# A change to a kernel

A Trainium2 kernel in raw Bass. Each change is traced through the code before it is run; then its result is given, and at the end why.

## The inputs

The reference program's inputs, by name, type and shape:

~~~text
x: float32 [4, 256, 256]
ctx_1024: float32 [4, 256, 128]
L0_xattn_in_proj_w: float32 [256, 128]
L0_xattn_conv_w: float32 [256, 4]
L0_xattn_conv_b: float32 [256]
L0_xattn_x_proj_w: float32 [40, 256]
L0_xattn_dt_proj_w: float32 [256, 8]
L0_xattn_dt_proj_b: float32 [256]
L0_xattn_A_log: float32 [256, 16]
L0_xattn_D: float32 [256]
L0_ffn_w_gate: float32 [1024, 256]
L0_ffn_w_up: float32 [1024, 256]
L0_ffn_w_down: float32 [256, 1024]
L1_xattn_in_proj_w: float32 [256, 128]
L1_xattn_conv_w: float32 [256, 1, 4]
L1_xattn_conv_b: float32 [256]
L1_xattn_x_proj_w: float32 [40, 256]
L1_xattn_dt_proj_w: float32 [256, 8]
L1_xattn_dt_proj_b: float32 [256]
L1_xattn_A_log: float32 [256, 16]
L1_xattn_D: float32 [256]
L1_ffn_gate_w: float32 [256, 8]
L1_ffn_w1: float32 [8, 256, 176]
L1_ffn_w3: float32 [8, 256, 176]
L1_ffn_w2: float32 [8, 176, 256]
~~~

## The kernel

This version passes the check below.

~~~python
import numpy as np
import concourse.bass as bass
from concourse import mybir
from contextlib import ExitStack
P = 128
B, L, DX = 4, 256, 256
TOK = B * L
CH = 512
NB = CH // L
NCH = TOK // CH
TT = CH // P
DM, DI, DS, DR, DC = 128, 256, 16, 8, 4
HV = DI // P
EB = P // DS
BH = P // EB
BP = HV * BH
NPASS = 2 * NCH
NBLK = NPASS * BP
KX = DX // P
HID = 1024
NE, EI = 8, 176
MOE = NE * EI
EPS = 1e-5
NPART = 3
PADW = DC - 1 + L
LEAD = 4
NDA, NHB = 5, 9
SUMLAG = 7
def tiles_of(p):
    return HID // P if p < NCH else MOE // P
def first_tile(p):
    return sum(tiles_of(i) for i in range(p))
def schedule():
    at = {}
    def put(slot, *step):
        at.setdefault(slot, []).append(step)
    for p in range(NPASS):
        s = BP * (p - 1)
        put(s - 12, "project", p)
        put(s - 10, "pad", p)
        for k in range(DC):
            put(s - 8 + k, "tap", p, k)
        put(s - 3, "conv_silu", p)
        for i in range(3):
            put(s - 1 + i, "project_bc", p, i)
            put(s + 1 + i, "keep_bc", p, i)
        put(s + 4, "project_dt", p)
        put(s + 6, "dt_bias", p)
        put(s + 7, "dt_abs", p)
        put(s + 8, "dt_exp", p)
        put(s + 9, "dt_ln", p)
        put(s + 11, "round_up", p)
        for h, k in ((0, s + 12), (1, s + 14)):
            put(k, "lost", p, h)
            put(k + 1 + h, "log_sum", p, h)
            put(k + 2 + 2 * h, "delta", p, h)
            put(k + 4 + 2 * h, "delta_u", p, h)
        for (q, h), k in zip(((0, 0), (1, 0), (0, 1), (1, 1)), (s + 15, s + 17, s + 19, s + 21)):
            put(k, "hi", p, q, h)
            put(k + 2, "rest", p, q, h)
            put(k + 3, "mid", p, q, h)
            put(k + 5, "lo", p, q, h)
        s = BP * p
        put(s + 10, "gate_stats", p)
        put(s + 11, "gate_aggr", p)
        put(s + 12, "gate_rstd", p)
        put(s + 14, "gate_shift", p)
        put(s + 15, "gate_silu", p)
        s = BP * (p + 1)
        moe = p >= NCH
        put(s + 7, "turn_y", p)
        put(s + 8, "add_y", p)
        put(s + 9, "ffn_stats", p)
        put(s + 10, "ffn_aggr", p)
        put(s + 11, "ffn_rstd", p)
        put(s + 13, "ffn_norm", p)
        put(s + 14, "turn_x", p)
        put(s + 15, "keep_xt", p)
        n = tiles_of(p)
        for i in range(2 * n):
            k = s + 17 + i
            put(k, "gate" if i % 2 == 0 else "up", p, i // 2)
            if i % 2 == 0:
                put(k + 1, "tanh", p, i // 2)
                put(k + 1, "silu", p, i // 2)
            else:
                put(k + 1, "hidden", p, i // 2)
        k = s + 17 + 2 * n + 1
        if moe:
            put(s + 17, "route", p)
            put(s + 18, "top2", p)
            put(s + 20, "route_exp", p)
            put(s + 22, "route_w", p)
            put(s + 24, "turn_w", p)
            put(s + 25, "keep_w", p)
            for t in range(n):
                j = s + max(27 + t, 20 + 2 * t)
                put(j, "weight", p, t)
                put(j + 1, "weigh", p, t)
            k = s + 20 + 2 * n
        for t in range(TT):
            put(k + t + t // 2, "down", p, t)
        put(k + 2, "add_down", p, 0)
        put(k + 5, "add_down", p, 1)
    return at
AT = schedule()
SLOTS = range(min(AT), max(AT) + 1)
def bank_uses():
    uses = []
    for slot in SLOTS:
        for step in AT.get(slot, []):
            kind, p = step[0], step[1]
            if kind in ("project", "project_dt", "turn_y", "turn_x"):
                uses += [(kind, p, i) for i in range(2)]
            elif kind in ("project_bc", "route", "turn_w", "gate", "up", "weight"):
                uses.append(step)
            elif kind == "down" and step[2] % 2 == 0:
                uses.append(("down", p, step[2] // 2))
    return {u: (n % 3, n // 3) for n, u in enumerate(uses)}
USE = bank_uses()
def build(nc, x, ctx_t, in_proj_t, channel, x_proj_t, dt_proj_t, a_log, w_gate_t, w_up_t, w_down_t,
          route_w, w1_t, w3_t, w2_t, sel_spread, sel_sum, perm, ident, sel_weight, small, out):
    f32, bf16, u32 = mybir.dt.float32, mybir.dt.bfloat16, mybir.dt.uint32
    ALU, ACT = mybir.AluOpType, mybir.ActivationFunctionType
    ctx = ExitStack()
    with ctx:
        def sb(name, shape, dt=f32):
            return ctx.enter_context(nc.sbuf_tensor(name, shape, dt))
        def sem(name):
            return ctx.enter_context(nc.semaphore(name))
        xs = sb("xs", [P, TOK // P, DX])
        ctxt = sb("ctxt", [P, TOK])
        inp = sb("inp", [P, 2, HV, P])
        chan = sb("chan", [P, 2, HV, 7])
        xpr = sb("xpr", [P, 2, HV, DR + 2 * DS])
        dtp = sb("dtp", [DR, 2, HV, P])
        alog = sb("alog", [P, 2, BP])
        wa, wb, wc = sb("wa", [P, KX * MOE]), sb("wb", [P, KX * MOE]), sb("wc", [P, MOE // P, DX])
        wg, wu = (w[:, 0:KX * HID].rearrange("p (k n) -> p k n", k=KX) for w in (wa, wb))
        w1, w3 = (w[:].rearrange("p (k n) -> p k n", k=KX) for w in (wa, wb))
        rw = sb("rw", [P, KX, NE])
        hid = sb("hid", [P, MOE // P, CH])
        sels32 = hid[0:NPART * 32, 4, :].rearrange("p (j n) -> p j n", j=4)
        selw32 = hid[0:NPART * NE, 0:3, :].rearrange("p a n -> p (a n)")[:, 0:MOE]
        sely = sb("sely", [P, 4, 32])
        prm = sb("prm", [P, P])
        idn = sb("idn", [P, P])
        sml = sb("sml", [P, NE + TT])
        sels = sb("sels", [NPART * 32, 4, P], bf16)
        selw = sb("selw", [NPART * NE, MOE], bf16)
        aneg = sb("aneg", [P, 2, BP])
        xbc = sb("xbc", [P, 2, HV, 2, EB, DS])
        dperm = sb("dperm", [P, 2, HV, P])
        xpad = sb("xpad", [P, HV, NB, PADW])
        conv = sb("conv", [P, HV, NB, L])
        u = sb("u", [P, 2, HV, CH])
        brep = sb("brep", [P, 2, CH])
        crep = sb("crep", [P, 2, CH])
        dtlo = sb("dtlo", [DR, CH])
        dtv = conv[:].rearrange("p h b l -> p (h b l)")
        dtt = sb("dtt", [P, HV * CH])
        dtl = sb("dtl", [P, HV * CH])
        dta = sb("dta", [P, HV * CH])
        val = sb("val", [P, 2, HV, CH])
        parts = sb("parts", [P, NPART, 2, HV, CH], bf16)
        stack = sb("stack", [NPART * 32, HV, 2, 4, CH], bf16)
        da = sb("da", [P, NDA, NB, L])
        hst = sb("hst", [P, NHB, CH])
        sz = sb("sz", [P, HV, CH])
        bns = [sb(f"bns{i}", [P, TT, 6]) for i in range(2)]
        mv = [sb(f"mv{i}", [P, TT, 2]) for i in range(2)]
        ve = [sb(f"ve{i}", [P, TT]) for i in range(2)]
        rstd = [sb(f"rstd{i}", [P, TT]) for i in range(2)]
        shift = sb("shift", [P, TT])
        xn = sb("xn", [P, TT, DX])
        xnt = sb("xnt", [P, KX, CH])
        th = sb("th", [P, 2, CH])
        lg = sb("lg", [P, TT, NE])
        top = sb("top", [P, TT, NE])
        tix = sb("tix", [P, TT, NE], u32)
        tif = sb("tif", [P, TT, 2])
        d21 = sb("d21", [P, TT])
        e21 = sb("e21", [P, TT])
        s21 = sb("s21", [P, TT])
        p1 = sb("p1", [P, TT])
        p2 = sb("p2", [P, TT])
        m1 = sb("m1", [P, TT, NE])
        m2 = sb("m2", [P, TT, NE])
        wtok = sb("wtok", [P, TT, NE])
        whb = sb("whb", [P, TT, NPART, NE], bf16)
        wr = sb("wr", [P, TT, 2, NE])
        wprt = sb("wprt", [P, TT, NPART, NE])
        wts = sb("wts", [NPART * NE, CH], bf16)
        def bank(name):
            return ctx.enter_context(nc.psum_tensor(name, [P, CH], f32))
        dps = [bank(f"dps{i}") for i in range(2)]
        ups = [bank(f"ups{i}") for i in range(2)]
        yps = bank("yps")
        gen = [bank(f"gen{i}") for i in range(3)]
        in_ctx, in_sel, in_x, in_ffn, in_moe, in_w = (sem(n) for n in (
            "in_ctx", "in_sel", "in_x", "in_ffn", "in_moe", "in_w"))
        consts_made, a_exp, a_made = sem("consts_made"), sem("a_exp"), sem("a_made")
        zeroed = sem("zeroed")
        bank_full = [sem(f"bank_full{i}") for i in range(3)]
        bank_read = [sem(f"bank_read{i}") for i in range(3)]
        tapped, u_ready = sem("tapped"), sem("u_ready")
        abs_ready, exp_ready, ln_ready, rounded, lost_ready, log_summed = (sem(n) for n in (
            "abs_ready", "exp_ready", "ln_ready", "rounded", "lost_ready", "log_summed"))
        delta_ready, delta_u_ready = sem("delta_ready"), sem("delta_u_ready")
        hi_ready, rest_ready, mid_ready, lo_ready = (sem(n) for n in (
            "hi_ready", "rest_ready", "mid_ready", "lo_ready"))
        stacked = [sem(f"stacked{h}") for h in range(HV)]
        delta_spread, decayed, u_spread, weighted, scanned, c_weighted, y_summed, y_gated = (sem(n) for n in (
            "delta_spread", "decayed", "u_spread", "weighted", "scanned", "c_weighted", "y_summed", "y_gated"))
        stats_made, aggregated, var_ready, rstd_ready = (
            [sem(f"{n}_{norm}") for norm in ("gate", "ffn")]
            for n in ("stats_made", "aggregated", "var_ready", "rstd_ready"))
        gate_shift, gate_ready, ffn_normed, tanh_ready = (sem(n) for n in (
            "gate_shift", "gate_ready", "ffn_normed", "tanh_ready"))
        routed, route_expd, weights_made = (sem(n) for n in ("routed", "route_expd", "weights_made"))
        stored = sem("stored")
        act_step, dve_step, pool_step = sem("act_step"), sem("dve_step"), sem("pool_step")
        block = ctx.enter_context(nc.Block())
        NIN = {"ctx": 5, "sel": 4, "x": 1, "ffn": 3, "moe": 4}
        def full(eng, use):
            b, n = USE[use]
            eng.wait_ge(bank_full[b], n + 1)
            return gen[b]
        def free(ins, use):
            ins.then_inc(bank_read[USE[use][0]], 1)
        def wait_read(eng, use):
            b, n = USE[use]
            eng.wait_ge(bank_read[b], n + 1)
        def tile_use(kind, n):
            p = max(i for i in range(NPASS) if first_tile(i) <= n)
            return kind, p, n - first_tile(p)
        def order(p, q, h):
            return 4 * p + 2 * h + q + 1
        def stack_parts(sync, p, h):
            sync.wait_ge(hi_ready, order(p, 1, h))
            sync.wait_ge(mid_ready, order(p, 1, h))
            sync.wait_ge(lo_ready, order(p, 1, h))
            if p >= 1:
                sync.wait_ge(delta_spread, BP * (p - 1) + BH * (h + 1))
                sync.wait_ge(u_spread, BP * (p - 1) + BH * (h + 1))
            for k in range(NPART):
                for s in range(4):
                    sync.dma_start(stack[32 * k:32 * k + 32, h, :, s, :],
                                   parts[32 * s:32 * s + 32, k, :, h, :]).then_inc(stacked[h], 16)
        @block.sync
        def _(sync):
            sync.dma_start(ctxt[:], ctx_t).then_inc(in_ctx, 16)
            sync.dma_start(inp[:], in_proj_t).then_inc(in_ctx, 16)
            sync.dma_start(chan[:], channel).then_inc(in_ctx, 16)
            sync.dma_start(xpr[:], x_proj_t).then_inc(in_ctx, 16)
            sync.dma_start(dtp[:], dt_proj_t).then_inc(in_ctx, 16)
            sync.dma_start(alog[:], a_log).then_inc(in_sel, 16)
            sync.dma_start(sels32, sel_spread).then_inc(in_sel, 16)
            sync.dma_start(sely[:], sel_sum).then_inc(in_sel, 16)
            sync.dma_start(prm[:], perm).then_inc(in_sel, 16)
            sync.dma_start(xs[:], x).then_inc(in_x, 16)
            sync.dma_start(idn[:], ident).then_inc(in_moe, 16)
            sync.dma_start(sml[:], small).then_inc(in_moe, 16)
            sync.dma_start(selw32, sel_weight).then_inc(in_moe, 16)
            sync.dma_start(rw[:], route_w).then_inc(in_moe, 16)
            sync.dma_start(wg, w_gate_t).then_inc(in_ffn, 16)
            sync.dma_start(wu, w_up_t).then_inc(in_ffn, 16)
            sync.dma_start(wc[:, 0:HID // P, :], w_down_t).then_inc(in_ffn, 16)
            for p in range(NPASS):
                for h in range(HV):
                    if p == NPASS - 1 and h == 1:
                        for w, to, use in ((w1_t, w1, ("gate", NCH - 1, HID // P - 1)),
                                           (w3_t, w3, ("up", NCH - 1, HID // P - 1)),
                                           (w2_t, wc[:], ("down", NCH - 1, 1))):
                            full(sync, use)
                            sync.dma_start(to, w).then_inc(in_w, 16)
                    stack_parts(sync, p, h)
            for c in range(NCH):
                for i in range(2):
                    p = NCH + c
                    wait_read(sync, ("down", p, i))
                    t = TT * c + 2 * i
                    sync.dma_start(out[:, t:t + 2, :], xs[:, t:t + 2, :]).then_inc(stored, 16)
            sync.wait_ge(stored, 16 * 2 * NCH)
        @block.tensor
        def _(pe):
            def claim(use):
                b, n = USE[use]
                if n >= 1:
                    pe.wait_ge(bank_read[b], n)
                return gen[b]
            def done(ins, use):
                ins.then_inc(bank_full[USE[use][0]], 1)
            def project(p):
                lay, c = divmod(p, NCH)
                if p == 0:
                    pe.wait_ge(in_ctx, 16 * NIN["ctx"])
                for h in range(HV):
                    ps = claim(("project", p, h))
                    done(nc.tensor.matmul(ps[:], inp[:, lay, h, :], ctxt[:, c * CH:(c + 1) * CH],
                                          start=True, stop=True), ("project", p, h))
            def project_bc(p, i):
                lay = p // NCH
                if i == 0:
                    pe.wait_ge(u_ready, 2 * (p + 1))
                    if p == 0:
                        pe.wait_ge(consts_made, 1)
                ps = claim(("project_bc", p, i))
                for h in range(HV):
                    lhs = xbc[:, lay, h, i].rearrange("p c n -> p (c n)") if i < 2 else xpr[:, lay, h, 0:DR]
                    o = ps[:] if i < 2 else ps[0:DR, :]
                    last = nc.tensor.matmul(o, lhs, u[:, p % 2, h, :], start=(h == 0), stop=(h == HV - 1))
                done(last, ("project_bc", p, i))
            def project_dt(p):
                lay = p // NCH
                wait_read(pe, ("project_bc", p, 2))
                for h in range(HV):
                    ps = claim(("project_dt", p, h))
                    done(nc.tensor.matmul(ps[:], dtp[:, lay, h, :], dtlo[:], start=True, stop=True),
                         ("project_dt", p, h))
            def spread(k, quantity, banks, ready):
                p, b = divmod(k, BP)
                h, i = divmod(b, BH)
                s, j = divmod(i, 4)
                if i == 0:
                    pe.wait_ge(stacked[h], 16 * 4 * NPART * (p + 1))
                nc.tensor.matmul(banks[k % 2][:], sels[:, j, :], stack[:, h, quantity, s, :],
                                 start=True, stop=True).then_inc(ready, 1)
            def delta_block(k):
                if k >= 2:
                    pe.wait_ge(decayed, k - 1)
                spread(k, 0, dps, delta_spread)
            def u_block(k):
                if k >= 2:
                    pe.wait_ge(scanned, k - 1)
                spread(k, 1, ups, u_spread)
            def sum_batch(m):
                half = m // 4
                p, h = divmod(half, HV)
                s = m % 4
                if s == 0:
                    if half >= 1:
                        pe.wait_ge(y_gated, half)
                    if m == 0:
                        pe.wait_ge(consts_made, 2)
                    nc.tensor.matmul(yps[:], dperm[:, p // NCH, h, :], u[:, p % 2, h, :],
                                     start=True, stop=False, skip_group_check=True)
                pe.wait_ge(c_weighted, 4 * m + 4)
                for j in range(4):
                    last = nc.tensor.matmul(yps[32 * j:32 * j + 32, :], sely[:, s, :], hst[:, (4 * m + j) % NHB, :],
                                            start=False, stop=(s == 3), skip_group_check=True)
                last.then_inc(y_summed, 1)
            def turn_y(p):
                if p == 0:
                    pe.wait_ge(in_moe, 16 * NIN["moe"])
                pe.wait_ge(y_gated, 2 * (p + 1))
                for i in range(2):
                    ps = claim(("turn_y", p, i))
                    for t in range(2):
                        for h in range(HV):
                            last = nc.tensor.transpose(ps[:, t * DX + h * P:t * DX + (h + 1) * P],
                                                       sz[:, h, (2 * i + t) * P:(2 * i + t + 1) * P], idn[:])
                    done(last, ("turn_y", p, i))
            def turn_x(p):
                pe.wait_ge(ffn_normed, p + 1)
                for k in range(KX):
                    ps = claim(("turn_x", p, k))
                    for t in range(TT):
                        last = nc.tensor.transpose(ps[:, t * P:(t + 1) * P], xn[:, t, k * P:(k + 1) * P], idn[:])
                    done(last, ("turn_x", p, k))
            def route(p):
                for k in range(KX):
                    wait_read(pe, ("turn_x", p, k))
                ps = claim(("route", p))
                for t in range(TT):
                    for k in range(KX):
                        last = nc.tensor.matmul(ps[:, t * NE:(t + 1) * NE], xnt[:, k, t * P:(t + 1) * P],
                                                rw[:, k, :], start=(k == 0), stop=(k == KX - 1))
                done(last, ("route", p))
            def turn_w(p):
                pe.wait_ge(weights_made, p - NCH + 1)
                ps = claim(("turn_w", p))
                for t in range(TT):
                    last = nc.tensor.transpose(ps[0:NPART * NE, t * P:(t + 1) * P],
                                               wprt[:, t].rearrange("p k e -> p (k e)"), idn[:])
                done(last, ("turn_w", p))
            def gate_or_up(p, t, which):
                if which == "gate" and t == 0:
                    for k in range(KX):
                        wait_read(pe, ("turn_x", p, k))
                    if p == 0:
                        pe.wait_ge(in_ffn, 16 * NIN["ffn"])
                    if p == NCH:
                        pe.wait_ge(in_w, 16 * 3)
                w = ((wg, wu) if p < NCH else (w1, w3))[which == "up"]
                ps = claim((which, p, t))
                for k in range(KX):
                    last = nc.tensor.matmul(ps[:], w[:, k, t * P:(t + 1) * P], xnt[:, k, :],
                                            start=(k == 0), stop=(k == KX - 1))
                done(last, (which, p, t))
            def weight(p, t):
                if t == 0:
                    wait_read(pe, ("turn_w", p))
                ps = claim(("weight", p, t))
                done(nc.tensor.matmul(ps[:], selw[:, t * P:(t + 1) * P], wts[:], start=True, stop=True),
                     ("weight", p, t))
            def down(p, t):
                n = tiles_of(p)
                i, o = divmod(t, 2)
                if o == 0:
                    ps = claim(("down", p, i))
                    wait_read(pe, ("up" if p < NCH else "weight", p, n - 1))
                else:
                    ps = gen[USE[("down", p, i)][0]]
                for k in range(n):
                    last = nc.tensor.matmul(ps[:, o * DX:(o + 1) * DX], hid[:, k, t * P:(t + 1) * P],
                                            wc[:, k, :], start=(k == 0), stop=(k == n - 1))
                if o == 1:
                    done(last, ("down", p, i))
            for slot in SLOTS:
                if 0 <= slot + LEAD < NBLK:
                    delta_block(slot + LEAD)
                if 0 <= slot + 2 < NBLK:
                    u_block(slot + 2)
                m, r = divmod(slot - SUMLAG, 4)
                if r == 0 and 0 <= m < NBLK // 4:
                    sum_batch(m)
                for kind, p, *at in AT.get(slot, []):
                    if kind == "project":
                        project(p)
                    elif kind == "project_bc":
                        project_bc(p, at[0])
                    elif kind == "project_dt":
                        project_dt(p)
                    elif kind == "turn_y":
                        turn_y(p)
                    elif kind == "turn_x":
                        turn_x(p)
                    elif kind == "route":
                        route(p)
                    elif kind == "turn_w":
                        turn_w(p)
                    elif kind == "gate":
                        gate_or_up(p, at[0], "gate")
                    elif kind == "up":
                        gate_or_up(p, at[0], "up")
                    elif kind == "weight":
                        weight(p, at[0])
                    elif kind == "down":
                        down(p, at[0])
        @block.scalar
        def _(act):
            steps = [0]
            def then(ins):
                steps[0] += 1
                ins.then_inc(act_step, 1)
                act.wait_ge(act_step, steps[0])
            def pad(p):
                if p == 0:
                    act.wait_ge(zeroed, 1)
                for h in range(HV):
                    ps = full(act, ("project", p, h))
                    if p >= 1:
                        act.wait_ge(tapped, DC * HV * p)
                    ins = nc.scalar.activation(xpad[:, h, :, DC - 1:], ps[:].rearrange("p (b l) -> p b l", b=NB),
                                               ACT.Copy)
                    free(ins, ("project", p, h))
            def conv_silu(p):
                lay = p // NCH
                if p >= 2:
                    act.wait_ge(y_summed, 8 * (p - 2) + 5)
                for h in range(HV):
                    act.wait_ge(tapped, DC * HV * p + HV * (DC - 1) + h + 1)
                    nc.scalar.activation(u[:, p % 2, h, :], conv[:, h].rearrange("p b l -> p (b l)"), ACT.Silu,
                                         bias=chan[:, lay, h, 4:5]).then_inc(u_ready, 1)
            def keep_bc(p, i):
                if p >= 2 and i == 0:
                    act.wait_ge(weighted, BP * (p - 1))
                if p >= 2 and i == 1:
                    act.wait_ge(c_weighted, BP * (p - 1))
                ps = full(act, ("project_bc", p, i))
                dst = (brep[:, p % 2, :], crep[:, p % 2, :], dtlo[:])[i]
                free(nc.scalar.activation(dst, ps[:] if i < 2 else ps[0:DR, :], ACT.Copy), ("project_bc", p, i))
            def dt_bias(p):
                if p >= 1:
                    act.wait_ge(delta_ready, 2 * p)
                for h in range(HV):
                    ps = full(act, ("project_dt", p, h))
                    free(nc.scalar.activation(dtv[:, h * CH:(h + 1) * CH], ps[:], ACT.Identity,
                                              bias=chan[:, p // NCH, h, 5:6]), ("project_dt", p, h))
            def dt_abs(p):
                for h in range(HV):
                    wait_read(act, ("project_dt", p, h))
                if p >= 1:
                    act.wait_ge(lost_ready, 2 * p)
                nc.scalar.activation(dtt[:], dtv, ACT.Abs).then_inc(abs_ready, 1)
            def dt_exp(p):
                act.wait_ge(abs_ready, p + 1)
                nc.scalar.activation(dtt[:], dtt[:], ACT.Exp, scale=-1.0).then_inc(exp_ready, 1)
            def dt_ln(p):
                act.wait_ge(exp_ready, p + 1)
                if p >= 1:
                    act.wait_ge(log_summed, 2 * p)
                nc.scalar.activation(dtl[:], dtt[:], ACT.Ln, bias=1.0).then_inc(ln_ready, 1)
            def hi(p, q, h):
                if q == 0:
                    act.wait_ge(delta_ready, 2 * p + h + 1)
                else:
                    act.wait_ge(delta_u_ready, 2 * p + h + 1)
                if p >= 1:
                    act.wait_ge(stacked[h], 16 * 4 * NPART * p)
                nc.scalar.activation(parts[:, 0, q, h, :], val[:, q, h, :], ACT.Copy).then_inc(hi_ready, 1)
            def mid(p, q, h):
                act.wait_ge(rest_ready, order(p, q, h))
                nc.scalar.activation(parts[:, 1, q, h, :], val[:, q, h, :], ACT.Copy).then_inc(mid_ready, 1)
            def decay(k):
                p, b = divmod(k, BP)
                if k == 0:
                    act.wait_ge(a_made, 1)
                    act.wait_ge(zeroed, 2)
                if k >= NDA:
                    act.wait_ge(scanned, k - NDA + 1)
                act.wait_ge(delta_spread, k + 1)
                nc.scalar.activation(da[:, k % NDA, :, 1:], dps[k % 2][:].rearrange("p (b l) -> p b l", b=NB)[:, :, 1:],
                                     ACT.Exp, scale=aneg[:, p // NCH, b:b + 1]).then_inc(decayed, 1)
            def gate_silu(p):
                act.wait_ge(gate_shift, p + 1)
                if p >= 1:
                    full(act, ("turn_y", p - 1, 1))
                for t in range(TT):
                    b, h = divmod(t, HV)
                    nc.scalar.activation(sz[:, h, b * L:(b + 1) * L], xs[:, TT * (p % NCH) + t, :], ACT.Silu,
                                         bias=shift[:, t:t + 1], scale=rstd[0][:, t:t + 1]).then_inc(gate_ready, 1)
            def keep_xt(p):
                for k in range(KX):
                    ps = full(act, ("turn_x", p, k))
                    ins = nc.scalar.activation(xnt[:, k, :], ps[:], ACT.Copy)
                    free(ins, ("turn_x", p, k))
            def tanh(p, t):
                n = first_tile(p) + t
                ps = full(act, ("gate", p, t))
                if n >= 2:
                    wait_read(act, tile_use("up", n - 2))
                nc.scalar.activation(th[:, n % 2, :], ps[:], ACT.Tanh, scale=0.5).then_inc(tanh_ready, 1)
            act.wait_ge(in_sel, 16 * NIN["sel"])
            nc.scalar.activation(aneg[:], alog[:], ACT.Exp).then_inc(a_exp, 1)
            for slot in SLOTS:
                if 0 <= slot + LEAD < NBLK:
                    decay(slot + LEAD)
                for kind, p, *at in AT.get(slot, []):
                    if kind == "pad":
                        pad(p)
                    elif kind == "conv_silu":
                        conv_silu(p)
                    elif kind == "keep_bc":
                        keep_bc(p, at[0])
                    elif kind == "dt_bias":
                        dt_bias(p)
                    elif kind == "dt_abs":
                        dt_abs(p)
                    elif kind == "dt_exp":
                        dt_exp(p)
                    elif kind == "dt_ln":
                        dt_ln(p)
                    elif kind == "hi":
                        hi(p, *at)
                    elif kind == "mid":
                        mid(p, *at)
                    elif kind == "gate_silu":
                        gate_silu(p)
                    elif kind == "keep_xt":
                        keep_xt(p)
                    elif kind == "tanh":
                        tanh(p, at[0])
                    elif kind == "route_exp":
                        act.wait_ge(routed, p - NCH + 1)
                        nc.scalar.activation(e21[:], d21[:], ACT.Exp).then_inc(route_expd, 1)
                    elif kind == "keep_w":
                        ps = full(act, ("turn_w", p))
                        ins = nc.scalar.activation(wts[:], ps[0:NPART * NE, :], ACT.Copy)
                        free(ins, ("turn_w", p))
        @block.vector
        def _(dve):
            steps = [0]
            def then(ins):
                steps[0] += 1
                ins.then_inc(dve_step, 1)
                dve.wait_ge(dve_step, steps[0])
            def tap(p, k):
                for h in range(HV):
                    w = chan[:, p // NCH, h, k:k + 1]
                    if k == 0:
                        wait_read(dve, ("project", p, h))
                        if p >= 1:
                            dve.wait_ge(delta_ready, 2 * (p - 1) + h + 1)
                        ins = nc.vector.tensor_scalar(conv[:, h], xpad[:, h, :, 0:L], w, None, ALU.mult)
                    else:
                        dve.wait_ge(tapped, DC * HV * p + HV * (k - 1) + h + 1)
                        ins = nc.vector.scalar_tensor_tensor(out=conv[:, h], in0=xpad[:, h, :, k:k + L], scalar=w,
                                                             in1=conv[:, h], op0=ALU.mult, op1=ALU.add)
                    ins.then_inc(tapped, 1)
            def round_up(p):
                dve.wait_ge(exp_ready, p + 1)
                if p >= 1:
                    dve.wait_ge(delta_ready, 2 * p)
                nc.vector.tensor_scalar(dta[:], dtt[:], 1.0, -1.0, ALU.add, ALU.add).then_inc(rounded, 1)
            def delta(p, h):
                dve.wait_ge(log_summed, 2 * p + h + 1)
                if p >= 1:
                    dve.wait_ge(lo_ready, order(p - 1, 0, h))
                nc.vector.scalar_tensor_tensor(out=val[:, 0, h, :], in0=dtv[:, h * CH:(h + 1) * CH], scalar=0.0,
                                               in1=dta[:, h * CH:(h + 1) * CH], op0=ALU.max, op1=ALU.add)\
                    .then_inc(delta_ready, 1)
            def times_b(k):
                p = k // BP
                dve.wait_ge(u_spread, k + 1)
                if k % BP == 0:
                    wait_read(dve, ("project_bc", p, 0))
                nc.vector.tensor_tensor(ups[k % 2][:], ups[k % 2][:], brep[:, p % 2, :], ALU.mult)\
                    .then_inc(weighted, 1)
            def scan(k):
                dve.wait_ge(decayed, k + 1)
                dve.wait_ge(weighted, k + 1)
                if k >= NHB:
                    dve.wait_ge(y_summed, (k - NHB) // 4 + 1)
                nc.vector.tensor_tensor_scan(hst[:, k % NHB, :], da[:, k % NDA].rearrange("p b l -> p (b l)"),
                                             ups[k % 2][:], 0.0, ALU.mult, ALU.add).then_inc(scanned, 1)
            def gate_y(half):
                p, h = divmod(half, HV)
                dve.wait_ge(y_summed, 4 * half + 4)
                dve.wait_ge(gate_ready, TT * (p + 1))
                nc.vector.tensor_tensor(sz[:, h, :], yps[:], sz[:, h, :], ALU.mult).then_inc(y_gated, 1)
            def stats(which, c):
                for i in range(TT):
                    nc.vector.bn_stats(bns[which][:, i, :], xs[:, TT * c + i, :]).then_inc(stats_made[which], 1)
            def aggregate(which, n):
                for i in range(TT):
                    dve.wait_ge(stats_made[which], TT * n + i + 1)
                    nc.vector.bn_aggr(mv[which][:, i, :], bns[which][:, i, :]).then_inc(aggregated[which], 1)
                dve.wait_ge(aggregated[which], TT * (n + 1))
                nc.vector.tensor_scalar(ve[which][:], mv[which][:, :, 1], EPS, None, ALU.add)\
                    .then_inc(var_ready[which], 1)
            def gate_stats(p):
                if p == 0:
                    dve.wait_ge(in_x, 16 * NIN["x"])
                if p >= NCH:
                    for i in range(2):
                        wait_read(dve, ("down", p - NCH, i))
                stats(0, p % NCH)
            def gate_shift_of(p):
                dve.wait_ge(rstd_ready[0], p + 1)
                if p >= 1:
                    dve.wait_ge(gate_ready, TT * p)
                nc.vector.scalar_tensor_tensor(out=shift[:], in0=mv[0][:, :, 0], scalar=-1.0, in1=rstd[0][:],
                                               op0=ALU.mult, op1=ALU.mult).then_inc(gate_shift, 1)
            def add_y(p):
                c = p % NCH
                for i in range(2):
                    ps = full(dve, ("turn_y", p, i))
                    t = TT * c + 2 * i
                    rows = xs[:, t:t + 2, :].rearrange("p a b -> p (a b)")
                    dve.wait_ge(gate_ready, TT * (p + 1))
                    ins = nc.vector.tensor_tensor(rows, ps[:], rows, ALU.add)
                    free(ins, ("turn_y", p, i))
            def ffn_stats(p):
                for i in range(2):
                    wait_read(dve, ("turn_y", p, i))
                stats(1, p % NCH)
            def ffn_norm(p):
                c = p % NCH
                dve.wait_ge(rstd_ready[1], p + 1)
                for t in range(TT):
                    ins = nc.vector.tensor_scalar(xn[:, t, :], xs[:, TT * c + t, :], mv[1][:, t, 0:1],
                                                  rstd[1][:, t:t + 1], ALU.subtract, ALU.mult)
                ins.then_inc(ffn_normed, 1)
            def silu(p, t):
                n = first_tile(p) + t
                dve.wait_ge(tanh_ready, n + 1)
                ps = full(dve, ("gate", p, t))
                ins = nc.vector.scalar_tensor_tensor(out=th[:, n % 2, :], in0=th[:, n % 2, :], scalar=1.0, in1=ps[:],
                                                     op0=ALU.add, op1=ALU.mult)
                free(ins, ("gate", p, t))
            def hidden(p, t):
                n = first_tile(p) + t
                wait_read(dve, ("gate", p, t))
                ps = full(dve, ("up", p, t))
                ins = nc.vector.scalar_tensor_tensor(out=hid[:, t, :], in0=th[:, n % 2, :], scalar=0.5, in1=ps[:],
                                                     op0=ALU.mult, op1=ALU.mult)
                free(ins, ("up", p, t))
            def weigh(p, t):
                wait_read(dve, ("up", p, t))
                ps = full(dve, ("weight", p, t))
                free(nc.vector.tensor_tensor(hid[:, t, :], ps[:], hid[:, t, :], ALU.mult), ("weight", p, t))
            def add_down(p, i):
                ps = full(dve, ("down", p, i))
                t = TT * (p % NCH) + 2 * i
                rows = xs[:, t:t + 2, :].rearrange("p a b -> p (a b)")
                ins = nc.vector.tensor_tensor(rows, ps[:], rows, ALU.add)
                free(ins, ("down", p, i))
            def top2(p):
                ps = full(dve, ("route", p))
                ins = nc.vector.tensor_copy(lg[:].rearrange("p t e -> p (t e)"), ps[:, 0:TT * NE])
                free(ins, ("route", p))
                wait_read(dve, ("route", p))
                for t in range(TT):
                    ins = nc.vector.max(top[:, t, :], lg[:, t, :])
                then(ins)
                for t in range(TT):
                    ins = nc.vector.max_index(tix[:, t, :], top[:, t, :], lg[:, t, :])
                then(ins)
                then(nc.vector.tensor_copy(tif[:], tix[:, :, 0:2]))
                nc.vector.tensor_tensor(d21[:], top[:, :, 1], top[:, :, 0], ALU.subtract).then_inc(routed, 1)
            def route_weights(p):
                dve.wait_ge(route_expd, p - NCH + 1)
                then(nc.vector.tensor_scalar(s21[:], e21[:], 1.0, None, ALU.add))
                then(nc.vector.reciprocal(p1[:], s21[:]))
                then(nc.vector.tensor_tensor(p2[:], e21[:], p1[:], ALU.mult))
                for t in range(TT):
                    nc.vector.tensor_scalar(m1[:, t, :], sml[:, 0:NE], tif[:, t, 0:1], p1[:, t:t + 1],
                                            ALU.is_equal, ALU.mult)
                    ins = nc.vector.tensor_scalar(m2[:, t, :], sml[:, 0:NE], tif[:, t, 1:2], p2[:, t:t + 1],
                                                  ALU.is_equal, ALU.mult)
                then(ins)
                then(nc.vector.tensor_tensor(wtok[:], m1[:], m2[:], ALU.add))
                left = wtok[:]
                for k in range(NPART):
                    then(nc.vector.tensor_copy(whb[:, :, k, :], left))
                    if k < NPART - 1:
                        then(nc.vector.tensor_tensor(wr[:, :, k, :], left, whb[:, :, k, :], ALU.subtract))
                        left = wr[:, :, k, :]
                nc.vector.tensor_copy(wprt[:], whb[:]).then_inc(weights_made, 1)
            nc.vector.memset(xpad[:, :, :, 0:DC - 1], 0.0).then_inc(zeroed, 1)
            nc.vector.memset(da[:, :, :, 0:1], 0.0).then_inc(zeroed, 1)
            dve.wait_ge(in_ctx, 16 * NIN["ctx"])
            for lay in range(2):
                for h in range(HV):
                    for i in range(2):
                        cols = xpr[:, lay, h, DR + i * DS:DR + (i + 1) * DS]
                        ins = nc.vector.tensor_copy(xbc[:, lay, h, i],
                                                    cols.unsqueeze(1).to_broadcast([P, EB, DS]))
            ins.then_inc(consts_made, 1)
            dve.wait_ge(in_sel, 16 * NIN["sel"])
            nc.vector.tensor_copy(sels[:], sels32)
            for lay in range(2):
                for h in range(HV):
                    ins = nc.vector.tensor_scalar(dperm[:, lay, h, :], prm[:], chan[:, lay, h, 6:7], None, ALU.mult)
            ins.then_inc(consts_made, 1)
            dve.wait_ge(a_exp, 1)
            nc.vector.tensor_scalar(aneg[:], aneg[:], -1.0, None, ALU.mult).then_inc(a_made, 1)
            for slot in SLOTS:
                if 0 <= slot < NBLK:
                    scan(slot)
                if 0 <= slot + 1 < NBLK:
                    times_b(slot + 1)
                half, r = divmod(slot - BH - 4, BH)
                if r == 0 and 0 <= half < NBLK // BH:
                    gate_y(half)
                if slot == 0:
                    dve.wait_ge(in_moe, 16 * NIN["moe"])
                    nc.vector.tensor_copy(selw[:], selw32).then_inc(consts_made, 1)
                for kind, p, *at in AT.get(slot, []):
                    if kind == "tap":
                        tap(p, at[0])
                    elif kind == "round_up":
                        round_up(p)
                    elif kind == "delta":
                        delta(p, at[0])
                    elif kind == "gate_stats":
                        gate_stats(p)
                    elif kind == "gate_aggr":
                        aggregate(0, p)
                    elif kind == "ffn_stats":
                        ffn_stats(p)
                    elif kind == "ffn_aggr":
                        aggregate(1, p)
                    elif kind == "gate_shift":
                        gate_shift_of(p)
                    elif kind == "add_y":
                        add_y(p)
                    elif kind == "ffn_norm":
                        ffn_norm(p)
                    elif kind == "top2":
                        top2(p)
                    elif kind == "route_w":
                        route_weights(p)
                    elif kind == "silu":
                        silu(p, at[0])
                    elif kind == "hidden":
                        hidden(p, at[0])
                    elif kind == "weigh":
                        weigh(p, at[0])
                    elif kind == "add_down":
                        add_down(p, at[0])
        @block.gpsimd
        def _(pool):
            def times_c(k):
                p = k // BP
                pool.wait_ge(scanned, k + 1)
                if k % BP == 0:
                    wait_read(pool, ("project_bc", p, 1))
                nc.gpsimd.tensor_tensor(hst[:, k % NHB, :], hst[:, k % NHB, :], crep[:, p % 2, :], ALU.mult)\
                    .then_inc(c_weighted, 1)
            def power(which, n):
                pool.wait_ge(var_ready[which], n + 1)
                if n == 0 and which == 0:
                    pool.wait_ge(in_moe, 16 * NIN["moe"])
                nc.gpsimd.tensor_tensor(rstd[which][:], ve[which][:], sml[:, NE:NE + TT], ALU.pow)\
                    .then_inc(rstd_ready[which], 1)
            def lost(p, h):
                pool.wait_ge(rounded, p + 1)
                part = slice(h * CH, (h + 1) * CH)
                nc.gpsimd.tensor_tensor(dta[:, part], dtt[:, part], dta[:, part], ALU.subtract).then_inc(lost_ready, 1)
            def log_sum(p, h):
                pool.wait_ge(ln_ready, p + 1)
                pool.wait_ge(lost_ready, 2 * p + h + 1)
                part = slice(h * CH, (h + 1) * CH)
                nc.gpsimd.tensor_tensor(dta[:, part], dta[:, part], dtl[:, part], ALU.add).then_inc(log_summed, 1)
            def delta_u(p, h):
                pool.wait_ge(delta_ready, 2 * p + h + 1)
                pool.wait_ge(u_ready, 2 * p + h + 1)
                if p >= 1:
                    pool.wait_ge(lo_ready, order(p - 1, 1, h))
                nc.gpsimd.tensor_tensor(val[:, 1, h, :], val[:, 0, h, :], u[:, p % 2, h, :], ALU.mult)\
                    .then_inc(delta_u_ready, 1)
            def rest(p, q, h):
                pool.wait_ge(hi_ready, order(p, q, h))
                if q == 0:
                    pool.wait_ge(delta_u_ready, 2 * p + h + 1)
                nc.gpsimd.tensor_tensor(val[:, q, h, :], val[:, q, h, :], parts[:, 0, q, h, :], ALU.subtract)\
                    .then_inc(rest_ready, 1)
            def lo(p, q, h):
                pool.wait_ge(mid_ready, order(p, q, h))
                nc.gpsimd.tensor_tensor(parts[:, 2, q, h, :], val[:, q, h, :], parts[:, 1, q, h, :], ALU.subtract)\
                    .then_inc(lo_ready, 1)
            for slot in SLOTS:
                if 0 <= slot < NBLK:
                    times_c(slot)
                for kind, p, *at in AT.get(slot, []):
                    if kind == "gate_rstd":
                        power(0, p)
                    elif kind == "ffn_rstd":
                        power(1, p)
                    elif kind == "lost":
                        lost(p, at[0])
                    elif kind == "log_sum":
                        log_sum(p, at[0])
                    elif kind == "delta_u":
                        delta_u(p, at[0])
                    elif kind == "rest":
                        rest(p, *at)
                    elif kind == "lo":
                        lo(p, *at)
def kernel(**inputs):
    import concourse.bacc as bacc
    from concourse.bass_utils import run_bass_kernel_spmd
    a = {k: np.ascontiguousarray(v) for k, v in inputs.items()}
    f = np.float32
    q = np.arange(P)
    chan_of_q = 32 * (q // 8 % 4) + 8 * (q // 32) + q % 8
    order = np.concatenate([h * P + chan_of_q for h in range(HV)])
    layers = ("L0_xattn_", "L1_xattn_")
    def stacked(name, lay_out):
        return np.stack([lay_out(a[n + name]) for n in layers])
    def rows(w):
        return w[order].reshape(HV, P, -1).transpose(1, 0, 2)
    def k_tiles(w):
        return w.reshape(-1, P, w.shape[-1]).transpose(1, 0, 2)
    def by_block(w):
        return w[order].reshape(HV * BH, EB * DS).T
    arrays = {
        "x": k_tiles(a["x"].reshape(TOK, DX)),
        "ctx_t": a["ctx_1024"].reshape(TOK, DM).T,
        "in_proj_t": stacked("in_proj_w", lambda w: w[order].reshape(HV, P, DM).transpose(2, 0, 1)).transpose(1, 0, 2, 3),
        "channel": np.stack([np.concatenate(
            [rows(a[n + "conv_w"].reshape(DI, DC))] + [rows(a[n + m].reshape(DI, 1)) for m in ("conv_b", "dt_proj_b", "D")],
            axis=-1) for n in layers], axis=1),
        "x_proj_t": stacked("x_proj_w", lambda w: rows(w.T)).transpose(1, 0, 2, 3),
        "dt_proj_t": stacked("dt_proj_w", lambda w: w[order].reshape(HV, P, DR).transpose(2, 0, 1)).transpose(1, 0, 2, 3),
        "a_log": stacked("A_log", by_block).transpose(1, 0, 2),
        "w_gate_t": k_tiles(a["L0_ffn_w_gate"].T),
        "w_up_t": k_tiles(a["L0_ffn_w_up"].T),
        "w_down_t": k_tiles(a["L0_ffn_w_down"].T),
        "route_w": k_tiles(a["L1_ffn_gate_w"]),
        "w1_t": k_tiles(a["L1_ffn_w1"].transpose(1, 0, 2).reshape(DX, MOE)),
        "w3_t": k_tiles(a["L1_ffn_w3"].transpose(1, 0, 2).reshape(DX, MOE)),
        "w2_t": k_tiles(a["L1_ffn_w2"].reshape(MOE, DX)),
    }
    r = np.arange(NPART * 32)
    arrays["sel_spread"] = np.stack([(r[:, None] % 32 == EB * j + q[None, :] // DS) for j in range(4)], 1).astype(f)
    arrays["sel_sum"] = np.stack([(EB * s + q[:, None] // DS == np.arange(32)[None, :]) for s in range(4)], 1).astype(f)
    arrays["perm"] = (chan_of_q[:, None] == q[None, :]).astype(f)
    arrays["ident"] = np.eye(P, dtype=f)
    arrays["sel_weight"] = (np.arange(NPART * NE)[:, None] % NE == np.arange(MOE)[None, :] // EI).astype(f)
    arrays["small"] = np.concatenate([np.tile(np.arange(NE, dtype=f), (P, 1)), np.full((P, TT), -0.5, f)], axis=1)
    nc = bacc.Bacc("TRN2", target_bir_lowering=False, num_devices=1)
    arrays = {k: np.ascontiguousarray(v) for k, v in arrays.items()}
    args = [nc.dram_tensor(k, v.shape, mybir.dt.float32, kind="ExternalInput").ap() for k, v in arrays.items()]
    out = nc.dram_tensor("out", (P, TOK // P, DX), mybir.dt.float32, kind="ExternalOutput").ap()
    build(nc, *args, out)
    got = run_bass_kernel_spmd(nc, [arrays], core_ids=[0]).results[0]["out"]
    return np.ascontiguousarray(got.transpose(1, 0, 2)).reshape(B, L, DX)
~~~

## The check

Each version is built for the chip and then run in the instruction-level simulator with its race detector on. The run must end, and the outputs must be finite and agree with the reference within bounds. A version can fail by a data race, a semaphore race, a deadlock, NaN or inf, wrong values, a read of memory that it has not written, or a refusal by the build. The simulator fills memory that was never written with NaN and refuses most reads of bytes that still belong to an earlier tile.

## Change 1, to the kernel above

~~~diff
--- before.py
+++ after.py
@@ -61,47 +61,52 @@
             put(k + 3, "mid", p, q, h)
             put(k + 5, "lo", p, q, h)
         s = BP * p
-        put(s + 10, "gate_stats", p)
-        put(s + 11, "gate_aggr", p)
-        put(s + 12, "gate_rstd", p)
-        put(s + 14, "gate_shift", p)
-        put(s + 15, "gate_silu", p)
+        put(s + 13, "gate_stats", p)
+        put(s + 14, "gate_aggr", p)
+        put(s + 15, "gate_rstd", p)
+        put(s + 17, "gate_shift", p)
+        put(s + 17, "gate_silu", p)
         s = BP * (p + 1)
-        moe = p >= NCH
-        put(s + 7, "turn_y", p)
-        put(s + 8, "add_y", p)
-        put(s + 9, "ffn_stats", p)
-        put(s + 10, "ffn_aggr", p)
-        put(s + 11, "ffn_rstd", p)
-        put(s + 13, "ffn_norm", p)
-        put(s + 14, "turn_x", p)
-        put(s + 15, "keep_xt", p)
-        n = tiles_of(p)
-        for i in range(2 * n):
-            k = s + 17 + i
-            put(k, "gate" if i % 2 == 0 else "up", p, i // 2)
-            if i % 2 == 0:
-                put(k + 1, "tanh", p, i // 2)
-                put(k + 1, "silu", p, i // 2)
-            else:
-                put(k + 1, "hidden", p, i // 2)
-        k = s + 17 + 2 * n + 1
-        if moe:
-            put(s + 17, "route", p)
-            put(s + 18, "top2", p)
-            put(s + 20, "route_exp", p)
-            put(s + 22, "route_w", p)
-            put(s + 24, "turn_w", p)
-            put(s + 25, "keep_w", p)
-            for t in range(n):
-                j = s + max(27 + t, 20 + 2 * t)
+        n, moe = tiles_of(p), p >= NCH
+        put(s + 6, "turn_y", p)
+        put(s + 7, "add_y", p)
+        put(s + 8, "ffn_stats", p)
+        put(s + 9, "ffn_aggr", p)
+        put(s + 10, "ffn_rstd", p)
+        put(s + 11, "ffn_norm", p)
+        put(s + 12, "turn_x", p)
+        put(s + 13, "keep_xt", p)
+        busy = {BP * q + k for q in range(-1, NPASS - 1) for k in (BP - 12, BP - 1, BP, BP + 1, BP + 4)}
+        free = (k for k in range(s + 14, s + 99) if k not in busy)
+        for t in range(n):
+            k = next(free)
+            put(k, "gate", p, t)
+            put(k, "tanh", p, t)
+            put(k + 1, "silu", p, t)
+            k = next(free)
+            put(k, "up", p, t)
+            put(k + 1, "hidden", p, t)
+            if moe:
+                j = max(s + 27 + t, k + 2)
                 put(j, "weight", p, t)
                 put(j + 1, "weigh", p, t)
-            k = s + 20 + 2 * n
+                if t == n - 1:
+                    next(free), next(free)
+            elif t == n - 1:
+                next(free)
+        if moe:
+            put(s + 15, "route", p)
+            put(s + 16, "top2", p)
+            put(s + 18, "route_exp", p)
+            put(s + 20, "route_w", p)
+            put(s + 23, "turn_w", p)
+            put(s + 24, "keep_w", p)
         for t in range(TT):
-            put(k + t + t // 2, "down", p, t)
-        put(k + 2, "add_down", p, 0)
-        put(k + 5, "add_down", p, 1)
+            for part in range(2):
+                k = next(free)
+                put(k, "down", p, t, part)
+            if t % 2:
+                put(k + 1, "add_down", p, t // 2)
     return at
 AT = schedule()
 SLOTS = range(min(AT), max(AT) + 1)
@@ -114,7 +119,7 @@
                 uses += [(kind, p, i) for i in range(2)]
             elif kind in ("project_bc", "route", "turn_w", "gate", "up", "weight"):
                 uses.append(step)
-            elif kind == "down" and step[2] % 2 == 0:
+            elif kind == "down" and step[2] % 2 == 0 and step[3] == 0:
                 uses.append(("down", p, step[2] // 2))
     return {u: (n % 3, n // 3) for n, u in enumerate(uses)}
 USE = bank_uses()
@@ -404,18 +409,18 @@
                 ps = claim(("weight", p, t))
                 done(nc.tensor.matmul(ps[:], selw[:, t * P:(t + 1) * P], wts[:], start=True, stop=True),
                      ("weight", p, t))
-            def down(p, t):
+            def down(p, t, part):
                 n = tiles_of(p)
                 i, o = divmod(t, 2)
-                if o == 0:
+                if o == 0 and part == 0:
                     ps = claim(("down", p, i))
                     wait_read(pe, ("up" if p < NCH else "weight", p, n - 1))
                 else:
                     ps = gen[USE[("down", p, i)][0]]
-                for k in range(n):
+                for k in range(n // 2 * part, n if part else n // 2):
                     last = nc.tensor.matmul(ps[:, o * DX:(o + 1) * DX], hid[:, k, t * P:(t + 1) * P],
                                             wc[:, k, :], start=(k == 0), stop=(k == n - 1))
-                if o == 1:
+                if o == 1 and part == 1:
                     done(last, ("down", p, i))
             for slot in SLOTS:
                 if 0 <= slot + LEAD < NBLK:
@@ -447,7 +452,7 @@
                     elif kind == "weight":
                         weight(p, at[0])
                     elif kind == "down":
-                        down(p, at[0])
+                        down(p, *at)
         @block.scalar
         def _(act):
             steps = [0]
~~~

### Trace

1. The diff, hunk by hunk.
 - `schedule()`, gate part: `gate_stats` to `gate_silu` move to 13, 14, 15, 17, 17 after `BP * p`.
 - `schedule()`, second part: `turn_y` to `keep_xt` move to s+6 to s+13. `gate`/`up` tiles take slots from a generator `free` that skips `busy`. `tanh` shares the slot of its `gate`. The routing steps and `weight` move.
 - `schedule()`, end: each `down` is split in two parts, one per free slot; `add_down` comes one slot after an odd `down`.
 - `bank_uses()`: a `down` pair counts once, at `step[3] == 0` of an even t. This touches the rotation over the three `gen` banks and `bank_full`/`bank_read`.
 - `down(p, t, part)`: claims at o == 0, part == 0; runs half of the k tiles; signals at o == 1, part == 1. The dispatch passes `*at`.

2. Constants: TT = 4, HV = 2, BP = 32, NCH = 2, NPASS = 4, NBLK = 128. `tiles_of` gives 8, 8, 11, 11. `busy` has q in -1..2, so it holds -12, -1, 0, 1, 4; 20, 31, 32, 33, 36; 52, 63, 64, 65, 68; 84, 95, 96, 97, 100.

3. Gate hunk. Could `gate_silu` precede its shift in the same slot? They sit on different engines, and `act.wait_ge(gate_shift, p + 1)` holds it. `shift` is rewritten only after `gate_ready >= TT * p`. The rewrite of `sz` waits for `full(act, ("turn_y", p - 1, 1))`; `turn_y(p-1)` sits at 32p+6, before 32p+17. For p = 2, `gate_stats` at 77 waits for `down(0, i)` reads, whose adds are at 72 and 76 on the same queue, so they are issued earlier. Closed.

4. Feed-forward tiles. `tanh` in the slot of `gate`: PE and ACT have separate queues, and `full(act, ("gate", p, t))` orders the read. The overwrite of `th[:, n % 2]` waits for the read of `up` n-2, which `hidden` signals. `silu` waits for `tanh_ready >= n + 1`, `hidden` for the read of the gate bank. Those waits are untouched, so the new slots give no race on `th`.

5. Split of `down`. For n = 8, part 0 runs `range(0, 4)` and part 1 `range(4, 8)`. For n = 11 the ranges are 0..4 and 5..10. `start` is true only at k = 0 and `stop` only at k = n-1. Each accumulation over columns `o * DX` is complete before the next o starts, and other matmuls between the parts go to other banks as long as the rotation allows. The arithmetic holds.

6. The bank stays claimed longer than before: from part 0 of t = 0 to part 1 of t = 1. Does the rotation come round to the same bank before the signal? The slots for p = 0, s = 32, start at 46:
 - tiles take 46, 47 / 48, 49 / 50, 51 / 53, 54 / 55, 56 / 57, 58 / 59, 60 / 61, 62; 52 is busy;
 - `elif t == n - 1: next(free)` burns 66, because 63, 64, 65 are busy;
 - `down(0, 0)` parts take 67 and 69 (68 busy); `down(0, 1)` parts take 70 and 71; `down(0, 2)` 72, 73; `down(0, 3)` 74, 75;
 - `add_down(0, 0)` sits at 72, `add_down(0, 1)` at 76.

7. Other bank uses between 67 and 71. `project_dt` of p = 3 is at 32·2 + 4 = 68 and takes two uses. `turn_y` of p = 1 is at 64 + 6 = 70 and takes two uses. `turn_y` is not in `busy`, and the generator does not avoid it. So `bank_uses()` enumerates
 - n: ("down", 0, 0) at 67,
 - n+1, n+2: ("project_dt", 3, 0) and (3, 1) at 68,
 - n+3, n+4: ("turn_y", 1, 0) and (1, 1) at 70.
 Since the bank is n % 3, ("turn_y", 1, 0) has the bank of ("down", 0, 0), directly after it.

8. Order within slot 70 on PE: the list follows put order, p = 0 before p = 1, so `down(0, 1, 0)` runs first, then `turn_y(1)`. Its `claim` does `pe.wait_ge(bank_read[b], n)` with the local index one above that of ("down", 0, 0). That value needs the read of ("down", 0, 0) to be counted.

9. Who counts that read? Only `add_down(0, 0)`, through `free(ins, ("down", p, i))`, after `full(dve, ("down", 0, 0))`. That `bank_full` increment is attached by `if o == 1 and part == 1: done(last, ...)`, in slot 71 of the PE stream. PE waits in slot 70 and never issues slot 71. Could another increment fill the count? Every use is freed exactly once, and later uses of the bank come after this claim, so the count stays one short. The `down` bank is held by PE while PE waits for it: a cycle on every schedule.

10. Does the same happen for p = 1? Its tiles take 78..83 and 85..94, 98 is burnt, `down` starts at 99 and uses 101, 102, 103. `turn_y(2)` at 102 takes only two uses, and no `project_dt` exists at 100. That pair would fit. The cycle belongs to p = 0.

11. Is anything met before slot 70? `selw32` over `hid` is read at slot 0, before `hidden` at 47. `hidden(1, 0)` needs the full bank of an `up` that PE issues after `down(0, 3)`. `ffn_stats` reads `xs` behind `wait_read` on the `turn_y` banks, which `add_y` signals, and `add_y` still waits for `gate_ready`. New operands keep the shapes and memories of the old ones. No race or unwritten read appears.

12. Weighing: the only fault found is certain. PE is forecast to stop at the claim for `turn_y(1)` in slot 70, waiting for a `bank_read` that depends on its own slot 71; DVE then stops in `add_y(1)` at slot 71, waiting for the `turn_y` bank, and the rest of the engines behind them. The forecast is a deadlock.

Verdict before the run: it deadlocks (chance of passing: 3 in 100).

### Result

The version deadlocked.

~~~text
DeadlockException: Deadlock detected!
simulate(): machine quiescent with 49 timeline(s) still parked — deadlock:
  core 0 I-170: parked on SemWait { wait: SyncWait { sync_type: semaphore, id: 126, ant_name: Some("hi_ready"), wait_mode: sem_ge_imm, wait_value: Some(14), wait_reg: None }, receive_overhead_ns: 0 }
  core 0 I-2002: parked on SemWait { wait: SyncWait { sync_type: semaphore, id: 132, ant_name: Some("delta_spread"), wait_mode: sem_ge_imm, wait_value: Some(76), wait_reg: None }, receive_overhead_ns: 8 }
  core 0 I-2977: parked on SemWait { wait: SyncWait { sync_type: semaphore, id: 111, ant_name: Some("bank_full1"), wait_mode: sem_ge_imm, wait_value: Some(17), wait_reg: None }, receive_overhead_ns: 11 }
  core 0 I-4066: parked on SemWait { wait: SyncWait { sync_type: semaphore, id: 136, ant_name: Some("scanned"), wait_mode: sem_ge_imm, wait_value: Some(73), wait_reg: None }, receive_overhead_ns: 35 }
[cut]
~~~

## Trying a fix

Steps 7 to 9 found it. `delta_spread` 76 is `decay(75)`, slot 71: PE stopped in slot 70. `bank_full1` 17 is `add_y(1)` at DVE slot 71, awaiting `("turn_y", 1, 0)`, ahead of `add_down(0, 0)` too. Both `turn_y` and `add_y` must therefore move one slot later.

~~~diff
--- before.py
+++ after.py
@@ -69,6 +69,6 @@
         s = BP * (p + 1)
         n, moe = tiles_of(p), p >= NCH
-        put(s + 6, "turn_y", p)
-        put(s + 7, "add_y", p)
+        put(s + 7, "turn_y", p)
+        put(s + 8, "add_y", p)
         put(s + 8, "ffn_stats", p)
         put(s + 9, "ffn_aggr", p)
~~~

In slot 71 PE now issues `down(0, 1, 1)` before `turn_y(1)`; in slot 72 DVE runs `add_down(0, 0)` before `add_y(1)`, because pass 0 is put first. `ffn_stats` stays in slot s+8 behind `add_y`. The later pairs, with `turn_y` at 103 and 135, also clear the rotation, as do the weight tiles. The risk is a fault after slot 70 that the deadlock hid; none was found. Chance of passing: 90 in 100.

The patched version passed the check.

The run confirms that the patch cures the fault; it was not run on a chip. It gives up the one slot by which the change had advanced `turn_y` and `add_y`; the rest of the change stays. The cause says "must therefore move one slot later", but that is one route: giving the banks out differently in `bank_uses()` could also keep `turn_y(1)` off the held bank.

## Why change 1 failed

The deciding rule comes from the code. `claim` waits until the previous use of a bank is read, and a `down` pair can be read only after its last part calls `done`. In the first kernel `down(0, 0)` and `down(0, 1)` filled slots 66 and 67, so no other use fell between claim and `done`. A chip would hang too, since the DVE read that must raise the awaited count itself waits for a later instruction of PE; not run.

The trace in hindsight. The forecast was right, and steps 6 to 9 decided it. Recounted, 46 uses precede `("down", 0, 0)`, so `(n % 3, n // 3)` gives it bank 1, index 15, and gives `("turn_y", 1, 0)`, use 49, bank 1, index 16.

One number is false. Step 11 says "before `hidden` at 47": `up` of tile 0 is at 47, and `hidden` is at `k + 1`, slot 48. The point there still holds.

Step 11's finding that nothing is met before slot 70 is borne out by the first run. The pass of the patched version adds that the deadlock hid no second fault from the check.

To carry over. When a matmul group that holds one PSUM bank is split over several schedule slots, list every bank claim that falls between its claim and its completion signal on the same queue, and check by the rotation that none returns to the held bank. Check also that the reader's queue reaches the read of the held bank before it waits for the use that claims that bank next.
